# A change to a kernel

A Trainium2 kernel in Tile for eight cores. Each change is traced through the code before it is run; then its result is given, and at the end why.

## The inputs

From the reference program:

~~~python
kernel_name = 'mk_seq_postln_d1_jaxref_r4_7d7797'
~~~

The reference program's inputs, by name, type and shape, before any split over the cores:

~~~text
L0_attn_x: bfloat16 [4, 1024, 256]
L0_attn_w_qkv: bfloat16 [768, 256]
L0_attn_b_qkv: bfloat16 [768]
L0_attn_w_out: bfloat16 [256, 256]
L0_attn_b_out: bfloat16 [256]
L0_ffn_router_w: bfloat16 [256, 64]
L0_ffn_router_b: bfloat16 [64]
L0_ffn_w1: bfloat16 [64, 256, 64]
L0_ffn_b1: bfloat16 [64, 64]
L0_ffn_w2: bfloat16 [64, 64, 256]
L0_ffn_b2: bfloat16 [64, 256]
L0_ffn_sw1: bfloat16 [2, 256, 512]
L0_ffn_sb1: bfloat16 [2, 512]
L0_ffn_sw2: bfloat16 [2, 512, 256]
L0_ffn_sb2: bfloat16 [2, 256]
~~~

## The kernel

This version passes the check below.

~~~python
import concourse.bass as bass
from concourse import mybir
F32 = mybir.dt.float32
BF16 = mybir.dt.bfloat16
F16 = mybir.dt.float16
AF = mybir.ActivationFunctionType
ALU = mybir.AluOpType
AX = mybir.AxisListType.X
ENG = mybir.EngineType
P = 128
def input_shard_spec():
    return {"L0_attn_x": (("core_a", "core_b"), None, None)}
def kernel(tc, ins, outs):
    nc = tc.nc
    out = outs[0]
    x = ins["L0_attn_x"][:, :, :].rearrange("o s d -> (o s) d")
    with (
        tc.sbuf_pool(name="const", bufs=1) as cp,
        tc.sbuf_pool(name="work", bufs=3) as wp,
        tc.psum_pool(name="pss", bufs=3) as pss,
        tc.psum_pool(name="pso", bufs=2) as pso,
        tc.manual_schedule(engines={ENG.SP, ENG.Pool}),
    ):
        ident = cp.tile([P, P], BF16, name="ident")
        warm = cp.tile([P, 512], BF16, name="warm")
        nc.vector.memset(warm[:], 0.0)
        nc.vector.memset(ident[:], 1.0)
        nc.gpsimd.affine_select(
            out=ident[:], in_=ident[:], compare_op=ALU.is_equal, fill=0.0, base=0, pattern=[[-1, P]], channel_multiplier=1
        )
        brqk = cp.tile([36, 4, 32], BF16, name="brqk")
        nc.vector.memset(brqk[:], 0.0)
        nc.vector.memset(brqk[0:4, :, 16:17], 1.0)
        wTp = cp.tile([P, 2, 2, 16, 32], BF16, name="wTp")
        nc.vector.memset(wTp[:, :, :, :, 16:32], 0.0)
        hv = nc.vector.partition_id() % 2
        idf = cp.tile([P, P], F16, name="idf")
        ngp = cp.tile([P, 4, 4, 4, 32], F16, name="ngp")
        va = cp.tile([P, 8, 16, 17], F16, name="va")
        mhalf = cp.tile([P, 2], F32, name="mhalf")
        xse = cp.tile([P, 2, 8, 17], F32, name="xse")
        cwT = cp.tile([66, 512], BF16, name="cwT")
        xs = cp.tile([P, 8, 256], BF16, name="xs")
        xres0 = cp.tile([P, 256], BF16, name="xres0")
        xa = x.rearrange("(a r) d -> r a d", a=2)
        wqkv = cp.tile([P, 6, 256], BF16, name="wqkv")
        wo = cp.tile([P, 2, 256], BF16, name="wo")
        brow = cp.tile([40, P], BF16, name="brow")
        bvc = cp.tile([P, 2, 1], BF16, name="bvc")
        bo_row = cp.tile([1, 256], BF16, name="bo_row")
        rw = cp.tile([P, 2, 64], BF16, name="rw")
        rb_bc = cp.tile([P, 64], BF16, name="rb_bc")
        w1s = cp.tile([P, 2, 64, 64], BF16, name="w1s")
        w2s = cp.tile([P, 32, 256], BF16, name="w2s")
        sw1s = cp.tile([P, 2, 2, 512], BF16, name="sw1s")
        sw2s = cp.tile([P, 2, 4, 256], BF16, name="sw2s")
        b2s = cp.tile([66, 256], BF16, name="b2s")
        scr = cp.tile([P, 1], BF16, name="scr")
        bqkv = ins["L0_attn_b_qkv"]
        nc.scalar.activation(scr[:], warm[:, 0:1], AF.Exp)
        nc.scalar.dma_start(out=wqkv[:], in_=ins["L0_attn_w_qkv"][:, :].rearrange("(t p) d -> p t d", p=P))
        nc.sync.dma_start(out=xs[:, 0:2, :], in_=xa[0:P, :, :])
        h = nc.sync.partition_id() % 2
        nc.sync.dma_start(
            out=xs[:, 2:5, :], in_=x[bass.ds(128 + h * 512, 384), :].rearrange("(t p) d -> p t d", p=P)
        )
        nc.sync.dma_start(
            out=xs[:, 5:8, :], in_=x[bass.ds(640 - h * 512, 384), :].rearrange("(t p) d -> p t d", p=P)
        )
        nc.gpsimd.dma_start(out=brqk[0:4, :, 0:16], in_=bqkv[256:512].rearrange("(u j d) -> u j d", j=4, d=16))
        nc.gpsimd.dma_start(out=brqk[32:36, :, 0:16], in_=bqkv[0:256].rearrange("(u j d) -> u j d", j=4, d=16))
        nc.gpsimd.tensor_copy(idf[:], ident[:])
        nc.gpsimd.memset(ngp[:].rearrange("p u t j c -> p (u t j c)"), 0.0)
        nc.gpsimd.memset(va[:, :, :, 16:17], 1.0)
        nc.gpsimd.memset(mhalf[:], -0.5)
        nc.gpsimd.memset(xse[64:128, :, :, :], 0.0)
        nc.gpsimd.memset(cwT[64:66, :], 1.0)
        nc.sync.dma_start(out=wo[:], in_=ins["L0_attn_w_out"][:, :].rearrange("(t p) d -> p t d", p=P))
        nc.sync.dma_start(out=bvc[:], in_=bqkv[512:768].rearrange("(k p o) -> p k o", p=P, o=1))
        nc.sync.dma_start(out=bo_row[:], in_=ins["L0_attn_b_out"][:].rearrange("(o d) -> o d", o=1))
        for a in range(2):
            nc.sync.dma_start(out=xres0[a * 64 : a * 64 + 64, :], in_=xa[bass.ds(h * 64, 64), a, :])
        nc.sync.dma_start(out=rw[:], in_=ins["L0_ffn_router_w"][:, :].rearrange("(p k) e -> p k e", k=2))
        nc.sync.dma_start(out=rb_bc[:], in_=ins["L0_ffn_router_b"][:].partition_broadcast(P))
        nc.sync.dma_start(out=brow[0:32, :], in_=ins["L0_ffn_b1"][:, :].rearrange("(m e) h -> m (e h)", e=2))
        nc.sync.dma_start(out=brow[32:40, :], in_=ins["L0_ffn_sb1"][:, :].rearrange("s (c p) -> (s c) p", p=P))
        nc.sync.dma_start(out=sw1s[:], in_=ins["L0_ffn_sw1"][:, :, :].rearrange("s (p k) h -> p s k h", k=2))
        nc.sync.dma_start(out=sw2s[:], in_=ins["L0_ffn_sw2"][:, :, :].rearrange("s (c p) d -> p s c d", p=P))
        nc.sync.dma_start(out=b2s[0:64, :], in_=ins["L0_ffn_b2"][:, :])
        nc.sync.dma_start(out=b2s[64:66, :], in_=ins["L0_ffn_sb2"][:, :])
        w1v = ins["L0_ffn_w1"][:, :, :].rearrange("e (p k) h -> p k e h", k=2)
        w2v = ins["L0_ffn_w2"][:, :, :].rearrange("e h d -> (e h) d").rearrange("(m p) d -> p m d", p=P)
        for i in range(4):
            for k in range(2):
                nc.sync.dma_start(out=w1s[:, k, i * 16 : i * 16 + 16, :], in_=w1v[:, k, i * 16 : i * 16 + 16, :])
            nc.sync.dma_start(out=w2s[:, i * 8 : i * 8 + 8, :], in_=w2v[:, i * 8 : i * 8 + 8, :])
        wTv = cp.tile([P, 2, 256], BF16, name="wTv")
        woT = cp.tile([P, 2, 256], BF16, name="woT")
        xT = cp.tile([P, 2, 1024], BF16, name="xT")
        xTo = cp.tile([P, 2, P], BF16, name="xTo")
        bcol = cp.tile([P, 40], F32, name="bcol")
        bqk = cp.tile([P, 8], F32, name="bqk")
        pw = pso.tile([P, 512], F32, name="pw", tag="o")
        for i in range(7):
            nc.tensor.matmul(pw[:], lhsT=warm[:, 0:P], rhs=warm[:], start=True, stop=True)
        pt = pss.tile([P, 2, 1024], BF16, name="pt", tag="s")
        for k in range(2):
            for t in range(6):
                nc.tensor.transpose(pt[:, k, t * P : t * P + P], wqkv[:, t, k * P : k * P + P], ident[:])
        def w_copy(cp_, k):
            cp_(
                wTp[:, k, :, :, 0:16].rearrange("p s a d -> p (s a) d"),
                pt[:, k, 0:512].rearrange("p (a d) -> p a d", d=16),
            )
        def x_transposes(c):
            px = pss.tile([P, 2, 1024], BF16, name="px", tag="s")
            for k in range(2):
                for t in range(4):
                    nc.tensor.transpose(
                        px[:, k, t * P : t * P + P], xs[:, c * 4 + t, k * P : k * P + P], ident[:]
                    )
            nc.scalar.copy(xT[:, 0, c * 512 : c * 512 + 512], px[:, 0, 0:512])
            nc.vector.tensor_copy(xT[:, 1, c * 512 : c * 512 + 512], px[:, 1, 0:512])
        w_copy(nc.scalar.copy, 0)
        w_copy(nc.vector.tensor_copy, 1)
        x_transposes(0)
        x_transposes(1)
        nc.scalar.copy(wTv[:, 0, :], pt[:, 0, 512:768])
        nc.scalar.copy(wTv[:, 1, :], pt[:, 1, 512:768])
        nc.vector.tensor_copy(
            xTo[:].rearrange("p k (a s r) -> p k a s r", a=2, s=1),
            xT[:, :, 0:256].rearrange("p k (a s r) -> p k a s r", a=2, s=2)[:, :, :, bass.ds(hv, 1), :],
        )
        pb_ = pso.tile([P, 1024], BF16, name="pb_", tag="o")
        nc.tensor.transpose(pb_[:, 0:36], brqk[:].rearrange("r j c -> r (j c)"), ident[0:36, 0:36])
        nc.vector.tensor_copy(bqk[:, 4:8], pb_[:, 0:4])
        nc.vector.tensor_scalar(bqk[:, 0:4], pb_[:, 32:36], 0.25, None, ALU.mult)
        qa = cp.tile([P, 4, 512], F16, name="qa")
        qb = cp.tile([P, 4, 512], F16, name="qb")
        kT = cp.tile([P, 4, 1024], F16, name="kT")
        kT8 = kT[:].rearrange("p u (t k) -> p u t k", k=P)
        def q_proj(u):
            pq = pso.tile([P, 512], F32, name="pq", tag="o")
            for k in range(2):
                lq = wTp[:, k, 0, 4 * u : 4 * u + 4, :].rearrange("p a d -> p (a d)")
                nc.tensor.matmul(
                    pq[:, 0:P], lhsT=lq, rhs=xTo[:, k, :], start=(k == 0), stop=False, skip_group_check=True
                )
                nc.tensor.matmul(
                    pq[:, P:512], lhsT=lq, rhs=xT[:, k, 256:640], start=False, stop=(k == 1), skip_group_check=True
                )
            nc.scalar.activation(qa[:, u, :], pq[:], AF.Identity, bias=bqk[:, u : u + 1], scale=0.25)
        def k_proj(u, c, eng=None):
            pk = pso.tile([P, 512], F32, name="pk", tag="o")
            for k in range(2):
                nc.tensor.matmul(
                    pk[:],
                    lhsT=wTp[:, k, 1, 4 * u : 4 * u + 4, :].rearrange("p a d -> p (a d)"),
                    rhs=xT[:, k, c * 512 : c * 512 + 512],
                    start=(k == 0),
                    stop=(k == 1),
                )
            kb = bqk[:, 4 + u : 5 + u]
            if eng == "dve":
                nc.vector.tensor_scalar(kT[:, u, c * 512 : c * 512 + 512], pk[:], kb, None, ALU.add)
            else:
                nc.scalar.activation(kT[:, u, c * 512 : c * 512 + 512], pk[:], AF.Identity, bias=kb)
        def v_proj(c):
            pv = pso.tile([P, 2, 256], F32, name="pv", tag="o")
            for i in range(2):
                for k in range(2):
                    nc.tensor.matmul(
                        pv[:, i, :],
                        lhsT=xT[:, k, (2 * c + i) * P : (2 * c + i) * P + P],
                        rhs=wTv[:, k, :],
                        start=(k == 0),
                        stop=(k == 1),
                    )
            nc.scalar.copy(
                va[:, 2 * c : 2 * c + 2, :, :].rearrange("p t a d -> p (t a) d")[:, :, 0:16],
                pv[:].rearrange("p t (a d) -> p (t a) d", d=16),
            )
        bo2 = cp.tile([1, 256], F16, name="bo2")
        ones = cp.tile([1, P], F16, name="ones")
        nc.gpsimd.memset(ones[:], 1.0)
        def side_consts():
            po = pso.tile([P, 1024], BF16, name="po", tag="o")
            for t in range(2):
                for k in range(2):
                    nc.tensor.transpose(
                        po[:, k * 256 + t * P : k * 256 + t * P + P], wo[:, t, k * P : k * P + P], ident[:]
                    )
            nc.tensor.transpose(po[:, 512:552], brow[:], ident[0:40, 0:40])
            nc.scalar.copy(woT[:].rearrange("p k d -> p (k d)"), po[:, 0:512])
            nc.scalar.copy(bcol[:], po[:, 512:552])
        def side_consts2():
            pbv = pso.tile([P, 512], F32, name="pbv", tag="o")
            for k in range(2):
                nc.tensor.matmul(pbv[0:1, 0:256], lhsT=bvc[:, k, :], rhs=woT[:, k, :], start=(k == 0), stop=(k == 1))
            nc.vector.tensor_tensor(bo2[:], pbv[0:1, 0:256], bo_row[:], ALU.add)
        mB = cp.tile([P, 2, 4, 2], F32, name="mB")
        mC = cp.tile([64, 2, 2, 4], F32, name="mC")
        ob = cp.tile([P, 4, 256], F16, name="ob")
        def max_steps(c, g):
            def far(jj, part):
                ka = 256 + 384 * part
                ps = pss.tile([P, 2, 512], F32, name="psx", tag="s")
                for ui in range(2):
                    for j2 in range(2):
                        r = (2 * jj + j2) * 32
                        nc.tensor.matmul(
                            ps[ui * 64 : ui * 64 + 64, j2, 0:384],
                            lhsT=qa[r : r + 32, 2 * g + ui, 0:64],
                            rhs=kT[r : r + 32, 2 * g + ui, ka : ka + 384],
                            start=True,
                            stop=True,
                            tile_position=(r, ui * 64),
                        )
                nc.vector.tensor_reduce(
                    mB[:, g, 2 * jj : 2 * jj + 2, part], ps[:, :, 0:384], AX, ALU.max, negate=True
                )
            def far_end():
                nc.vector.tensor_tensor(mB[:, g, :, 0], mB[:, g, :, 0], mB[:, g, :, 1], ALU.min)
                for ui in range(2):
                    nc.vector.tensor_copy(mC[:, g, ui, :], mB[ui * 64 : ui * 64 + 64, g, :, 0])
            def near_end():
                nc.vector.tensor_tensor(
                    ngp[0:64, 2 * g : 2 * g + 2, 0, :, 16],
                    ngp[0:64, 2 * g : 2 * g + 2, 0, :, 16],
                    mC[:, g, :, :],
                    ALU.min,
                )
            def near(u, jj):
                ps = pss.tile([P, 2, 2, 256], F32, name="ps1", tag="s")
                for t2 in range(2):
                    t = 2 * c + t2
                    for j2 in range(2):
                        r = (2 * jj + j2) * 32
                        nc.tensor.matmul(
                            ps[:, j2, t2, :].rearrange("p (a k) -> p a k", a=2),
                            lhsT=qa[r : r + 32, u, t * P : t * P + P],
                            rhs=kT8[r : r + 32, u, 0 : t + 2 : t + 1, :],
                            start=True,
                            stop=True,
                        )
                nc.vector.tensor_reduce(
                    ngp[:, u, 2 * c : 2 * c + 2, 2 * jj : 2 * jj + 2, 16].rearrange("p t j -> p j t"),
                    ps[:],
                    AX,
                    ALU.max,
                    negate=True,
                )
            def last():
                near(2 * g + 1, 1)
                if c == 0:
                    near_end()
            def far_last():
                far(1, 1)
                far_end()
            steps = [lambda: near(2 * g, 0), lambda: near(2 * g, 1), lambda: near(2 * g + 1, 0)]
            if c == 0:
                steps += [lambda: far(0, 0), lambda: far(0, 1), lambda: far(1, 0), far_last]
            return steps + [last]
        def max_insert(c, g):
            pg = pss.tile([P, 2, 256], F32, name="pg", tag="s")
            for ui in range(2):
                u = 2 * g + ui
                nc.tensor.matmul(
                    pg[:, ui, :],
                    lhsT=idf[:],
                    rhs=qa[:, u, c * 256 : c * 256 + 256],
                    start=(ui == 0),
                    stop=False,
                    skip_group_check=True,
                )
            for ui in range(2):
                u = 2 * g + ui
                for t2 in range(2):
                    nc.tensor.matmul(
                        pg[:, ui, t2 * P : t2 * P + P],
                        lhsT=ngp[:, u, 2 * c + t2, :, :].rearrange("p j c -> p (j c)"),
                        rhs=idf[:],
                        start=False,
                        stop=True,
                        skip_group_check=True,
                    )
            nc.scalar.copy(qb[:, 2 * g : 2 * g + 2, c * 256 : c * 256 + 256], pg[:])
        def scores(pieces):
            w = sum(q1 - q0 for _, _, _, q0, q1 in pieces[0])
            ps = pss.tile([P, 2, 512], F32, name="ps2", tag="s")
            off = 0
            for i in range(len(pieces[0])):
                for j2 in range(2):
                    j, u, kt, q0, q1 = pieces[j2][i]
                    nc.tensor.matmul(
                        ps[:, j2, off : off + q1 - q0],
                        lhsT=kT[j * 32 : j * 32 + 32, u, kt * P : kt * P + P],
                        rhs=qb[j * 32 : j * 32 + 32, u, q0:q1],
                        start=True,
                        stop=True,
                    )
                off += q1 - q0
            pT = wp.tile([P, 2, 512], F16, name="pT", bufs=6)
            nc.scalar.activation(pT[:, :, 0:w], ps[:, :, 0:w], AF.Exp)
            return pT
        def attend_steps(c, g):
            st = {}
            own = [(2 * c + t2 + 1, (2 * c + t2) * P) for t2 in range(2)]
            def views():
                if "pos" not in st:
                    pos = pso.tile([P, 512], F32, name="pos", tag="o")
                    st["pos"] = pos
                    st["pov"] = pos[:, 0:272].rearrange("p (t a d) -> p t a d", t=2, a=8)
                    st["pox"] = pos[:, 272:408].rearrange("p (j d) -> p j d", j=4)
                return st["pov"], st["pox"]
            def near_s(u, jj):
                st[u, jj] = scores(
                    [
                        [(j, u, 0, c * 256, c * 256 + 256)] + [(j, u, kt, q0, q0 + P) for kt, q0 in own]
                        for j in (2 * jj, 2 * jj + 1)
                    ]
                )
            def near_v(u, jj):
                first = "pos" not in st
                pov, _ = views()
                pA = st[u, jj]
                for j2 in range(2):
                    j = 2 * jj + j2
                    for t2 in range(2):
                        for i, kt in enumerate((0, own[t2][0])):
                            nc.tensor.matmul(
                                pov[:, t2, (u % 2) * 4 + j, :],
                                lhsT=pA[:, j2, i * 256 + t2 * P : i * 256 + t2 * P + P],
                                rhs=va[:, kt, 4 * u + j, :],
                                start=first,
                                stop=False,
                                skip_group_check=True,
                            )
                            first = False
            def far_s(jj, kts):
                st["x", jj, kts] = scores(
                    [
                        [(j, 2 * g + ui, kt, 0, 64) for kt in kts for ui in range(2)]
                        for j in (2 * jj, 2 * jj + 1)
                    ]
                )
            def far_v(jj, kts):
                _, pox = views()
                pX = st["x", jj, kts]
                for j2 in range(2):
                    j = 2 * jj + j2
                    for i, kt in enumerate(kts):
                        nc.tensor.matmul(
                            pox[:, j, :].rearrange("p (a d) -> p a d", a=2),
                            lhsT=pX[:, j2, i * P : i * P + P],
                            rhs=va[:, kt, 8 * g : 8 * g + 8, :].rearrange("p (a j) d -> p j a d", a=2)[:, j, :, :],
                            start=False,
                            stop=False,
                            skip_group_check=True,
                        )
            def close():
                pov, pox = views()
                rd = wp.tile([P, 2, 8], F32, name="rd")
                obv = ob[:, 2 * c : 2 * c + 2, g * P : g * P + P].rearrange("p t (a d) -> p t a d", d=16)
                if c == 0:
                    for ui in range(2):
                        nc.vector.tensor_copy(
                            xse[0:64, g, ui * 4 : ui * 4 + 4, :],
                            pox[ui * 64 : ui * 64 + 64, :, ui * 17 : ui * 17 + 17],
                        )
                    s0 = wp.tile([P, 8, 17], F32, name="s0")
                    nc.vector.tensor_tensor(s0[:], pov[:, 0, :, :], xse[:, g, :, :], ALU.add)
                    srcs = [s0[:], pov[:, 1, :, :]]
                    for t2 in range(2):
                        nc.vector.reciprocal(rd[:, t2, :], srcs[t2][:, :, 16])
                        nc.vector.tensor_tensor(
                            obv[:, t2, :, :],
                            srcs[t2][:, :, 0:16],
                            rd[:, t2, :].unsqueeze(2).to_broadcast([P, 8, 16]),
                            ALU.mult,
                        )
                else:
                    nc.vector.reciprocal(rd[:], pov[:, :, :, 16])
                    nc.vector.tensor_tensor(
                        obv, pov[:, :, :, 0:16], rd[:].unsqueeze(3).to_broadcast([P, 2, 8, 16]), ALU.mult
                    )
            pairs = []
            for ui in range(2):
                for jj in range(2):
                    u = 2 * g + ui
                    pairs.append((lambda u=u, jj=jj: near_s(u, jj), lambda u=u, jj=jj: near_v(u, jj)))
            if c == 0:
                for jj in range(2):
                    for kts in ((2, 3, 4, 5), (6, 7)):
                        pairs.append(
                            (lambda jj=jj, kts=kts: far_s(jj, kts), lambda jj=jj, kts=kts: far_v(jj, kts))
                        )
            return pairs, close
        oT = cp.tile([P, 2, 512], F16, name="oT")
        x1 = cp.tile([P, 4, 256], F16, name="x1")
        x1T = cp.tile([P, 2, 512], F16, name="x1T")
        mine0 = cp.tile([P, 2, 256], BF16, name="mine0")
        every0 = cp.tile([P, 8, 2, 256], BF16, name="every0")
        mine1 = [cp.tile([P, 256], BF16, name=f"mine1{t2}") for t2 in range(2)]
        every1 = [cp.tile([P, 8, 256], BF16, name=f"every1{t2}") for t2 in range(2)]
        cwd = [nc.dram_tensor(f"cwd{c}", [64, 256], BF16) for c in range(2)]
        cwb = [cp.tile([P, 32, 256], BF16, name=f"cwb{c}") for c in range(2)]
        def layernorm(dst, y):
            n = y.shape[1]
            st = wp.tile([P, n, 6], F32, name=f"st{n}")
            mv = wp.tile([P, n, 2], F32, name=f"mv{n}")
            for i in range(n):
                nc.vector.bn_stats(st[:, i, :], y[:, i, :])
            for i in range(n):
                nc.vector.bn_aggr(mv[:, i, :], st[:, i, :])
            rs = wp.tile([P, n], F32, name=f"rs{n}")
            ve = wp.tile([P, n], F32, name=f"ve{n}")
            nc.vector.tensor_scalar(ve[:], mv[:, :, 1], 1e-5, None, ALU.add)
            nc.gpsimd.tensor_tensor(rs[:], ve[:], mhalf[:, 0:n], ALU.pow)
            for i in range(n):
                nc.vector.tensor_scalar(
                    dst[:, i, :], y[:, i, :], mv[:, i, 0:1], rs[:, i : i + 1], ALU.subtract, ALU.mult
                )
        def post_steps(c):
            ts = (2 * c, 2 * c + 1)
            sl = slice(c * 256, c * 256 + 256)
            st = {}
            def p1():
                pto = pss.tile([P, 2, 2, P], F16, name="pto", tag="s")
                for t in ts:
                    for k in range(2):
                        nc.tensor.transpose(pto[:, k, t % 2, :], ob[:, t, k * P : k * P + P], idf[:])
                nc.vector.tensor_copy(oT[:, :, sl], pto[:].rearrange("p k t q -> p k (t q)"))
            def p2a():
                pa = pss.tile([P, 2, 256], F32, name="pa", tag="s")
                st["pa"] = pa
                for t in ts:
                    nc.tensor.matmul(
                        pa[:, t % 2, :], lhsT=ones[:], rhs=bo2[:], start=(t % 2 == 0), stop=False, skip_group_check=True
                    )
                    nc.tensor.matmul(
                        pa[:, t % 2, :],
                        lhsT=ident[:],
                        rhs=xres0[:] if t == 0 else xs[:, t + 1, :],
                        start=False,
                        stop=False,
                        skip_group_check=True,
                    )
            def p2():
                pa = st["pa"]
                for t in ts:
                    for k in range(2):
                        nc.tensor.matmul(
                            pa[:, t % 2, :],
                            lhsT=oT[:, k, t * P : t * P + P],
                            rhs=woT[:, k, :],
                            start=False,
                            stop=(k == 1),
                            skip_group_check=True,
                        )
                layernorm(x1[:, 2 * c : 2 * c + 2, :], pa[:])
            def p3():
                ptx = pss.tile([P, 2, 2, P], F16, name="ptx", tag="s")
                for t in ts:
                    for k in range(2):
                        nc.tensor.transpose(
                            ptx[:, k, t % 2, :], x1[:, t, :].rearrange("p (c k) -> p k c", k=2)[:, k, :], idf[:]
                        )
                nc.vector.tensor_copy(x1T[:, :, sl], ptx[:].rearrange("p k t q -> p k (t q)"))
            def r1():
                pl = pss.tile([P, 2, 64], F32, name="pl", tag="s")
                for t2 in range(2):
                    t = 2 * c + t2
                    for k in range(2):
                        nc.tensor.matmul(
                            pl[:, t2, :],
                            lhsT=x1T[:, k, t * P : t * P + P],
                            rhs=rw[:, k, :],
                            start=(k == 0),
                            stop=(k == 1),
                        )
                lg = wp.tile([P, 2, 64], F32, name="lg")
                nc.vector.tensor_tensor(lg[:], pl[:], rb_bc[:].unsqueeze(1).to_broadcast([P, 2, 64]), ALU.add)
                m8 = wp.tile([P, 2, 8], F32, name="m8")
                for t2 in range(2):
                    nc.vector.max(m8[:, t2, :], lg[:, t2, :])
                dl = wp.tile([P, 2, 64], F32, name="dl")
                nc.vector.tensor_tensor(dl[:], lg[:], m8[:, :, 0:1].to_broadcast([P, 2, 64]), ALU.subtract)
                z = wp.tile([P, 2, 64], F32, name="z")
                for t2 in range(2):
                    nc.vector.match_replace(z[:, t2, :], m8[:, t2, :], lg[:, t2, :], -3.0e38)
                sel = wp.tile([P, 2, 64], F32, name="sel")
                nc.vector.tensor_tensor(sel[:], z[:], lg[:], ALU.not_equal)
                st["dl"], st["sel"] = dl, sel
            def r2():
                sel = st["sel"]
                th = wp.tile([P, 2, 64], F32, name="th")
                nc.scalar.activation(th[:], st["dl"][:], AF.Tanh, scale=0.5)
                de = wp.tile([P, 2, 64], F32, name="de")
                nc.vector.tensor_scalar(de[:], th[:], -1.0, 1.0, ALU.mult, ALU.add)
                nc.vector.reciprocal(de[:], de[:])
                em = wp.tile([P, 2, 64], F32, name="em")
                nc.vector.scalar_tensor_tensor(em[:], th[:], 1.0, sel[:], ALU.add, ALU.mult)
                sm = wp.tile([P, 2], F32, name="sm")
                for t2 in range(2):
                    nc.vector.scalar_tensor_tensor(
                        em[:, t2, :], em[:, t2, :], 1.0, de[:, t2, :], ALU.mult, ALU.mult, accum_out=sm[:, t2 : t2 + 1]
                    )
                rc = wp.tile([P, 2], F32, name="rc")
                nc.vector.reciprocal(rc[:], sm[:])
                cw = wp.tile([P, 2, 64], BF16, name="cw")
                for t2 in range(2):
                    nc.vector.tensor_scalar(cw[:, t2, :], em[:, t2, :], rc[:, t2 : t2 + 1], None, ALU.mult)
                st["cw"] = cw
            def r3():
                pc = pss.tile([P, 2, P], BF16, name="pc", tag="s")
                for t2 in range(2):
                    nc.tensor.transpose(pc[0:64, t2, :], st["cw"][:, t2, :], ident[:])
                nc.vector.tensor_copy(
                    cwT[0:64, c * 256 : c * 256 + 256], pc[0:64, :, :].rearrange("p t q -> p (t q)")
                )
                nc.sync.dma_start(out=cwd[c][:, :], in_=cwT[0:64, c * 256 : c * 256 + 256])
                cv = cwd[c][:, :].rearrange("(m e) t -> e m t", e=2)
                for m0, m1 in ((0, 4), (4, 16), (16, 32)):
                    for e in range(2):
                        nc.sync.dma_start(
                            out=cwb[c][e * 64 : e * 64 + 64, m0:m1, :], in_=cv[e, m0:m1, :].partition_broadcast(64)
                        )
            return [p1, p2, p3, r1, r2, r3, p2a]
        def ffn_steps(c):
            sl = slice(c * 256, c * 256 + 256)
            st = {}
            last = c == 1
            def one(grp):
                shared = grp < 2
                ph = pss.tile([P, 4, 256], F32, name="ph", tag="s")
                for i in range(4):
                    mi = 4 * (grp - 2) + i
                    for k in range(2):
                        if shared:
                            lhsT = sw1s[:, grp, k, i * P : i * P + P]
                        else:
                            lhsT = w1s[:, k, 2 * mi : 2 * mi + 2, :].rearrange("p e h -> p (e h)")
                        nc.tensor.matmul(ph[:, i, :], lhsT=lhsT, rhs=x1T[:, k, sl], start=(k == 0), stop=(k == 1))
                hs = wp.tile([P, 4, 256], BF16, name="hs", bufs=5)
                for i in range(4):
                    bi = 32 + 4 * grp + i if shared else 4 * (grp - 2) + i
                    nc.scalar.activation(hs[:, i, :], ph[:, i, :], AF.Silu, bias=bcol[:, bi : bi + 1])
                st[grp] = hs
            def mul(grp):
                if grp >= 2:
                    hs = st[grp]
                    hw = wp.tile([P, 4, 256], BF16, name="hw", bufs=5)
                    m0 = 4 * (grp - 2)
                    n = 2 if last and grp == 9 else 4
                    for i in range(0, 4, n):
                        nc.vector.tensor_tensor(
                            hw[:, i : i + n, :], hs[:, i : i + n, :], cwb[c][:, m0 + i : m0 + i + n, :], ALU.mult
                        )
                    st[grp] = hw
            def two(grp, tiles=(0, 1)):
                if grp == 0:
                    if c == 0:
                        acc = pso.tile([P, 2, 256], F32, name="acc", tag="o")
                        st["acc"] = [acc[:, 0, :], acc[:, 1, :]]
                        st["all"] = acc
                    else:
                        st["acc"] = [pso.tile([P, 256], F32, name=f"acc{t2}", tag="o")[:] for t2 in range(2)]
                acc = st["acc"]
                for t2 in tiles:
                    for i in range(4):
                        w2 = sw2s[:, grp, i, :] if grp < 2 else w2s[:, 4 * (grp - 2) + i, :]
                        nc.tensor.matmul(
                            acc[t2],
                            lhsT=st[grp][:, i, t2 * P : t2 * P + P],
                            rhs=w2,
                            start=(grp == 0 and i == 0 and (t2 == 0 or c == 1)),
                            stop=(grp == 9 and i == 3),
                            skip_group_check=True,
                        )
                    if grp == 2:
                        t = 2 * c + t2
                        nc.tensor.matmul(
                            acc[t2],
                            lhsT=cwT[:, t * P : t * P + P],
                            rhs=b2s[:],
                            start=False,
                            stop=False,
                            skip_group_check=True,
                        )
                    if grp == 1 and c == 1:
                        nc.tensor.matmul(
                            acc[t2], lhsT=idf[:], rhs=x1[:, 2 + t2, :], start=False, stop=False, skip_group_check=True
                        )
            def close(t2=None):
                if c == 0:
                    z2 = wp.tile([P, 2, 256], F32, name="y")
                    nc.vector.tensor_tensor(z2[:], st["all"][:], x1[:, 0:2, :], ALU.add)
                    layernorm(mine0[:], z2[:])
                else:
                    layernorm(mine1[t2][:].unsqueeze(1), st["acc"][t2].unsqueeze(1))
            return [lambda i=i: one(i) for i in range(10)], [lambda i=i: mul(i) for i in range(10)], two, close
        of = out[:, :, :].rearrange("b s d -> (b s) d")
        o4 = of.rearrange("(r t p) d -> p r t d", r=8, t=4)
        o64 = of.rearrange("(b s q p) d -> s p b q d", b=4, s=2, q=8)
        mA0 = max_steps(0, 0)
        mA1 = max_steps(0, 1)
        mB0 = max_steps(1, 0)
        mB1 = max_steps(1, 1)
        k_proj(0, 0)
        q_proj(0)
        mA0[0]()
        q_proj(1)
        k_proj(1, 0)
        mA0[1]()
        k_proj(0, 1)
        k_proj(1, 1)
        mA0[2]()
        q_proj(2)
        mA0[3]()
        k_proj(2, 0)
        k_proj(2, 1)
        mA0[4]()
        q_proj(3)
        k_proj(3, 0)
        mA0[5]()
        k_proj(3, 1)
        mA0[6]()
        v_proj(0)
        mA0[7]()
        v_proj(1)
        mA1[0]()
        v_proj(2)
        mA1[1]()
        max_insert(0, 0)
        v_proj(3)
        mA1[2]()
        pA = post_steps(0)
        pB = post_steps(1)
        sA0, closeA0 = attend_steps(0, 0)
        sA1, closeA1 = attend_steps(0, 1)
        sB0, closeB0 = attend_steps(1, 0)
        sB1, closeB1 = attend_steps(1, 1)
        fill = [
            [mA1[3]],
            [mA1[4]],
            [mA1[5]],
            [mA1[6]],
            [mA1[7]],
            [mB0[0]],
            [mB0[1]],
            [lambda: max_insert(0, 1)],
            [mB0[2]],
            [mB0[3]],
            [mB1[0]],
            [lambda: max_insert(1, 0), mB1[1]],
            [mB1[2]],
            [mB1[3]],
            [side_consts],
            [lambda: max_insert(1, 1), side_consts2],
            [],
            [pA[6]],
            [],
            [pA[0]],
            [pA[1]],
            [],
            [],
            [],
        ]
        pend = []
        closes = {7: closeA0, 15: closeA1, 19: closeB0, 23: closeB1}
        def value(n):
            while pend and pend[0][0] <= n:
                i, v = pend.pop(0)
                v()
                if i in closes:
                    closes[i]()
        for i, (s, v) in enumerate(sA0 + sA1 + sB0 + sB1):
            if i == 8:
                for f in fill[8]:
                    f()
                fill[8] = []
            s()
            for f in fill[i]:
                f()
            value(i - 2)
            pend.append((i, v))
        nc.scalar.activation(scr[:], warm[:, 0:1], AF.Silu)
        value(22)
        pA[2]()
        value(23)
        with tc.collective(
            replica_groups=[list(range(8))], shared_outs=[every0[:], every1[0][:], every1[1][:]], sems=3
        ) as cc:
            recv = cc.sems
            oneA, mulA, twoA, closeA = ffn_steps(0)
            oneB, mulB, twoB, closeB = ffn_steps(1)
            one = oneA + oneB
            mul = mulA + mulB
            two = [lambda i=i: twoA(i) for i in range(10)] + [lambda i=i: twoB(i) for i in range(6)]
            before = {0: [pA[3]], 1: [pA[4]], 2: [two[0], pA[5]], 3: [two[1]], 4: [pB[6], pB[0]], 5: [pB[1]], 7: [pB[2]]}
            before |= {8: [pB[3]], 9: [pB[4]], 11: [pB[5]]}
            for i in range(20):
                for f in before.get(i, []):
                    f()
                one[i]()
                mul[i]()
                if i >= 6:
                    two[i - 4]()
                if i == 13:
                    closeA()
                    cc.remote_dma_broadcast_einops(
                        every0[:], mine0[:], remote_sem=recv[0], repeat="R p t d -> S p R t d"
                    )
                    cc.wait_inc(recv[0], 16, acquire=[every0[:]])
                    nc.sync.dma_start(out=o4[:, :, 1, :], in_=every0[:, :, 1, :])
                    for s in range(2):
                        for q in range(2):
                            nc.sync.dma_start(
                                out=o64[s, :, :, q, :],
                                in_=every0[s * 64 : s * 64 + 64, :, 0, :].rearrange("p (b h) d -> p h b d", b=4)[
                                    :, q, :, :
                                ],
                            )
            for grp, t2 in ((6, 0), (7, 0), (8, 0), (6, 1), (9, 0), (7, 1), (8, 1), (9, 1)):
                twoB(grp, (t2,))
                if grp == 9:
                    closeB(t2)
                    cc.remote_dma_broadcast_einops(
                        every1[t2][:], mine1[t2][:], remote_sem=recv[1 + t2], repeat="R p d -> S p R d"
                    )
            for t2 in range(2):
                cc.wait_inc(recv[1 + t2], 16, acquire=[every1[t2][:]])
                nc.sync.dma_start(out=o4[:, :, 2 + t2, :], in_=every1[t2][:])
~~~

## The check

Each version is built for the chip and then run in the instruction-level simulator with its race detector on. The run must end, and the outputs must be finite and agree with the reference within bounds. A version can fail by a data race, a semaphore race, a deadlock, NaN or inf, wrong values, a read of memory that it has not written, or a refusal by the build. The simulator fills memory that was never written with NaN and refuses most reads of bytes that still belong to an earlier tile. Tile gives a tile its slot at its first write; tiles of one tag take their slots in the order in which the code first writes them, while other ready work may be reordered; a deadlock over slots is found when the kernel is built.

## Change 1, to the kernel above

~~~diff
--- before.py
+++ after.py
@@ -285,6 +285,7 @@
                         skip_group_check=True,
                     )
             nc.scalar.copy(qb[:, 2 * g : 2 * g + 2, c * 256 : c * 256 + 256], pg[:])
+        last_pT = [None]
         def scores(pieces):
             w = sum(q1 - q0 for _, _, _, q0, q1 in pieces[0])
             ps = pss.tile([P, 2, 512], F32, name="ps2", tag="s")
@@ -302,6 +303,7 @@
                 off += q1 - q0
             pT = wp.tile([P, 2, 512], F16, name="pT", bufs=6)
             nc.scalar.activation(pT[:, :, 0:w], ps[:, :, 0:w], AF.Exp)
+            last_pT[0] = pT
             return pT
         def attend_steps(c, g):
             st = {}
@@ -542,7 +544,7 @@
                         else:
                             lhsT = w1s[:, k, 2 * mi : 2 * mi + 2, :].rearrange("p e h -> p (e h)")
                         nc.tensor.matmul(ph[:, i, :], lhsT=lhsT, rhs=x1T[:, k, sl], start=(k == 0), stop=(k == 1))
-                hs = wp.tile([P, 4, 256], BF16, name="hs", bufs=5)
+                hs = wp.tile([P, 4, 256], BF16, name="hs", bufs=10)
                 for i in range(4):
                     bi = 32 + 4 * grp + i if shared else 4 * (grp - 2) + i
                     nc.scalar.activation(hs[:, i, :], ph[:, i, :], AF.Silu, bias=bcol[:, bi : bi + 1])
@@ -550,14 +552,12 @@
             def mul(grp):
                 if grp >= 2:
                     hs = st[grp]
-                    hw = wp.tile([P, 4, 256], BF16, name="hw", bufs=5)
                     m0 = 4 * (grp - 2)
                     n = 2 if last and grp == 9 else 4
                     for i in range(0, 4, n):
                         nc.vector.tensor_tensor(
-                            hw[:, i : i + n, :], hs[:, i : i + n, :], cwb[c][:, m0 + i : m0 + i + n, :], ALU.mult
-                        )
-                    st[grp] = hw
+                            hs[:, i : i + n, :], hs[:, i : i + n, :], cwb[c][:, m0 + i : m0 + i + n, :], ALU.mult
+                        )
             def two(grp, tiles=(0, 1)):
                 if grp == 0:
                     if c == 0:
@@ -659,10 +659,10 @@
             [side_consts],
             [lambda: max_insert(1, 1), side_consts2],
             [],
-            [pA[6]],
+            [],
             [],
             [pA[0]],
-            [pA[1]],
+            [pA[6], pA[1]],
             [],
             [],
             [],
@@ -685,7 +685,7 @@
                 f()
             value(i - 2)
             pend.append((i, v))
-        nc.scalar.activation(scr[:], warm[:, 0:1], AF.Silu)
+        nc.scalar.activation(scr[:], last_pT[0][:, 0, 0:1], AF.Silu)
         value(22)
         pA[2]()
         value(23)
@@ -698,16 +698,18 @@
             one = oneA + oneB
             mul = mulA + mulB
             two = [lambda i=i: twoA(i) for i in range(10)] + [lambda i=i: twoB(i) for i in range(6)]
-            before = {0: [pA[3]], 1: [pA[4]], 2: [two[0], pA[5]], 3: [two[1]], 4: [pB[6], pB[0]], 5: [pB[1]], 7: [pB[2]]}
-            before |= {8: [pB[3]], 9: [pB[4]], 11: [pB[5]]}
+            before = {0: [pA[3], pA[4]], 3: [pB[0]], 4: [pA[5], two[0]], 5: [pB[6], pB[1], two[1]], 6: [pB[2]]}
+            before |= {7: [pB[3]], 8: [pB[4]], 9: [pB[5]]}
+            lag = {i: [i - 6] for i in range(8, 14)}
+            lag |= {14: [8, 9], 15: [10, 11], 16: [12], 17: [13], 18: [14], 19: [15]}
             for i in range(20):
                 for f in before.get(i, []):
                     f()
                 one[i]()
                 mul[i]()
-                if i >= 6:
-                    two[i - 4]()
-                if i == 13:
+                for g in lag.get(i, []):
+                    two[g]()
+                if i == 14:
                     closeA()
                     cc.remote_dma_broadcast_einops(
                         every0[:], mine0[:], remote_sem=recv[0], repeat="R p t d -> S p R t d"
~~~

### Trace

1. Hunks in diff order.
 - `last_pT = [None]` and `last_pT[0] = pT`: a Python reference to the newest `pT` tile (pool work, 6 slots).
 - `hs` goes from 5 to 10 slots; `hw` disappears, and `mul` writes into `hs` in place, reading `cwb[c]`.
 - `fill[17]` becomes empty and `pA[6]` (p2a) moves to `fill[20]`, ahead of `pA[1]`: pool pss, tag "s".
 - The table-warming Silu reads `last_pT[0][:, 0, 0:1]` in place of `warm`.
 - `before` is rewritten: r1, r2 and r3 of half 0 and all steps of half 1 land at other trips.
 - `lag` replaces `if i >= 6: two[i - 4]()`; `closeA` moves from trip 13 to 14. This touches `acc` (pool pso, tag "o"), `every0` and `recv[0]`.

2. Silu operand. Is the element written, and is its tile still held? The last call of `scores` is at i = 23 of the attention loop, a `near_s` of sB1 with pieces 256+128+128, so w = 512 and `pT[:, :, 0:w]` covers column 0 of half 0. No `pT` is allocated afterwards, so nothing takes its slot before the read. The input is F16 in SBUF and the output is `scr` in BF16, on ScalarE. The operand is legal; it merely ties the Silu behind the last Exp.

3. `hs` space. One tile is 4*256*2 = 2048 bytes per partition. Before: 5 + 5 tiles = 20480 bytes; after: 10 tiles = 20480 bytes. The space is unchanged.

4. `hs` slots. Tile n+10 takes the slot of tile n, so it is enough that `two[n]` precedes `one[n+10]` in the code. `two[0]` is at trip 4 and `two[1]` at 5, against one[10] and one[11]. `lag` gives two[2] at 8, two[3] at 9, up to two[7] at 13, against one[12] to one[17]. two[8] and two[9] are at 14, against one[18] and one[19]. Each release stands earlier than the write that needs it, so this tag makes no cycle.

5. In-place multiply. Could `two` read `hs` before the product? `two[2]` stands at trip 8 and `mul[2]` at trip 2; the tile is the same object, so the read follows the last write to it as a tracked dependency. Groups 0 and 1 skip `mul` by `if grp >= 2`. Output and first input name the same elements at the same positions; both inputs are BF16, start at partition 0 and lie in SBUF, so neither quadrants nor a shifted overlap come into play.

6. The p2a move. `fill[20]` runs `pA[6]` then `pA[1]`: `st["pa"]` is set before p2 uses it. p1 stays in `fill[19]`, so `oT` is written first. One pss slot is now held for less time. `bo2` comes from `side_consts2` in `fill[15]`, which is earlier.

7. Half 1 chain. p1 at trip 3, p2a and p2 at 5, p3 at 6, r1 at 7, r2 at 8, r3 at 9. `x1T` columns 256:512 are written at trip 6 and first read by one[10] at trip 10. `cwb[1]` is filled by r3 at trip 9 and first read by mul[12] at trip 12. That order holds.

8. Half 0 chain. r1 and r2 are at trip 0, and r3 (`pA[5]`) is at trip 4: `4: [pA[5], two[0]]`. Who reads `cwb[0]`, and when? The loop body is `before`, then `one[i]()`, then `mul[i]()`. By hand:
 - Trip 0: r1, r2, one(0), mul(0) skips.
 - Trip 1: one(1), mul(1) skips.
 - Trip 2: `before` has no key 2. one(2) writes `hs`; mul(2) has m0 = 4*(2-2) = 0 and n = 4, so VectorE reads `cwb[0][:, 0:4, :]`.
 - Trip 3: pB[0]; one(3); mul(3) reads `cwb[0][:, 4:8, :]`.
 - Trip 4: only now does r3 run, with its DMA `out=cwb[c][e * 64 : e * 64 + 64, m0:m1, :]`.
 
 The old table had `2: [two[0], pA[5]]`, before mul(2).

9. Does any other line write `cwb[0]` earlier? It is made by `cp.tile([P, 32, 256], BF16, name=f"cwb{c}")`, with no memset and no load at the top; the only writer is the DMA loop in r3. Could scheduling move r3's DMA ahead of mul(2)? Dependencies follow traced order: the DMA comes after the read, so it is a write-after-read that must wait for mul(2) and mul(3). No schedule can therefore feed these two multiplies. A tile also gets its slot at its first write, so at trip 2 `cwb[0]` has none in traced order. Its bytes are unwritten either way, and this is an actual fault.

10. How would it show? Either the read is refused as a read of memory without a prior write, or the filled NaN enters `hs` for groups 2 and 3, then `acc` through two[2] and two[3] at trips 8 and 9. The read comes before any NaN output, and the unwritten read is the root.

11. Remaining: `acc`. two[8] and two[9] run at trip 14, then `closeA` reads `st["all"]` complete. two[10] at trip 15 takes both pso slots after that close. The trailing list begins at group 6 of half 1, after two[15] (group 5) at trip 19, so all ten groups are summed once. `cwT[0:64, 0:256]` is written at trip 4, before two[2] at trip 8. The broadcast and `wait_inc` move together by one trip, and the increments of `recv[0]` do not change in number. Nothing precedes the fault of step 8.

12. Weighing. Slots, space, PSUM and semaphores hold. The certain fault is that mul(2) and mul(3) read `cwb[0]` two trips before r3 first writes it, on every schedule. The forecast is a read of never-written memory; NaN in the outputs is the second way it could be reported.

Verdict before the run: it reads memory that it has not written, or goes out of bounds (chance of passing: 3 in 100).

### Result

The version read memory that it had not written, or went out of bounds.

~~~text
concourse.bass_interp.WorkerFailure: Worker process crashed during simulation: 1 (exit code 1), 2 (exit code 1), 3 (exit code 1), 4 (exit code 1), 5 (exit code 1), 6 (exit code 1), 7 (exit code 1), 8 (exit code 1)
Worker 1 raised RuntimeError: Attempt to read data for sbuf tensor cwb0_257 (id: 54) accessed memory that's uninitialized
(The other workers' errors are in this exception's `raised`, and on stderr.)
~~~

## Trying a fix

Step 8 found it: the message's cwb0 is cwb[0], read by mul(2) while pA[5], its only writer, waits for key 4 of before. The 257 and id 54 are the tile's labels. Key 2 puts pA[5] ahead of mul(2); two[0] may stay at 4.

~~~diff
--- before.py
+++ after.py
@@ -699,5 +699,5 @@
             mul = mulA + mulB
             two = [lambda i=i: twoA(i) for i in range(10)] + [lambda i=i: twoB(i) for i in range(6)]
-            before = {0: [pA[3], pA[4]], 3: [pB[0]], 4: [pA[5], two[0]], 5: [pB[6], pB[1], two[1]], 6: [pB[2]]}
+            before = {0: [pA[3], pA[4]], 2: [pA[5]], 3: [pB[0]], 4: [two[0]], 5: [pB[6], pB[1], two[1]], 6: [pB[2]]}
             before |= {7: [pB[3]], 8: [pB[4]], 9: [pB[5]]}
             lag = {i: [i - 6] for i in range(8, 14)}
~~~

r3 of half 0 now precedes mul(2), and its DMAs fill all 32 rows of cwb[0]; st["cw"] exists since trip 0. The tile pc only takes its pss slot earlier in the tag's order and is released by its copy to cwT. The hs and acc orders stay unchanged, with no added space. The chief remaining risk is a fault further on that the early stop concealed. Chance of passing: 90 in 100.

The patched version passed the check.

The pass confirms that with `pA[5]` at key 2 the read of `cwb[0]` is fed; the patched version was not run on a chip. The patch cures the fault and gives up r3's move to trip 4. By the code, key 1 would also put r3 ahead of mul(2), after r2 at trip 0 (not run). The pass proves no other hunk alone.

## Why change 1 failed

The rule that decides: most reads of a tile, these multiplies' among them, need a write to the bytes they read that stands before them in code order. A write traced later is ordered behind the read as a write-after-read and cannot feed it. The rule fits the stated check and the message. The message does not give the instruction; mul(2) is the likely one.

Before the change, `2: [two[0], pA[5]]` protected these lines.

By the code, a chip would be harmed too: groups 2 and 3 of half 0 would be multiplied by whatever the SBUF held, giving wrong outputs (not run).

The trace in hindsight. Steps 8 and 9 decided it: the hand run of trips 0 to 4 and the search for another writer of `cwb[0]` both hold. Recounted: 20480 bytes for `hs` and `hw` together before and for `hs` after, `two[n]` before `one[n+10]` for all ten slots, and half 1 with r3 at trip 9 against mul[12] at trip 12; all agree.

Three side remarks are false and harmless. Step 1 says that r1 of half 0 and all steps of half 1 land at other trips, but r1 (`pA[3]`) stays at trip 0 and p2 of half 1 (`pB[1]`) at trip 5. Step 7 says that `x1T` columns 256:512 are first read by one[10], but r1 of half 1 reads them at trip 7, still after p3 writes them at trip 6. Step 12 says that mul(2) and mul(3) read `cwb[0]` two trips before r3 writes it, but this holds for mul(2) only: mul(3), at trip 3, reads it one trip before.

Step 10 left two displays open, a refused read or NaN; the result settles it as the refused read. No second fault was named, and the patched version, which shares the other hunks, passed the check. No step rested on left-out lines.

To carry over. When a software-pipelined loop's step table is rearranged, run the first trips by hand and check for each tile that the writes its first reader needs still stand before that reader, whichever of the two has moved.
